# Odd-quad context join re-sourced from the SBUF copy, its semaphore waits re-drawn, and row-tiled warm-up matmuls added to the opening score loop

A Trainium2 kernel in raw Bass, reviewed for correctness before it was run.

## The reference

~~~python
import numpy as np
import jax
import jax.numpy as jnp
def _softmax(x, axis=-1):
    return jax.nn.softmax(x, axis=axis)
def _gelu(x):
    return jax.nn.gelu(x, approximate=True)
def _silu(x):
    return jax.nn.silu(x)
def _sigmoid(x):
    return jax.nn.sigmoid(x)
def _layernorm(x, axis=-1, eps=1e-05):
    m = jnp.mean(x, axis=axis, keepdims=True)
    v = jnp.var(x, axis=axis, keepdims=True)
    return (x - m) / jnp.sqrt(v + eps)
def _scatter_add(tgt, idx, src, axis=0):
    return tgt.at[idx].add(src)
def _segment_sum(src, seg, n):
    return jax.ops.segment_sum(src, seg, n)
kernel_name = 'mk_xattn_ffn_d1_seqx_r4_b64dce'
def setup_inputs(seed: int=0):
    np.random.seed(seed)
    _w = jnp.asarray
    def _rec_inputs():
        import jax
        import jax.numpy as jnp
        _rk = jax.random.key(seed)
        x = -0.0002928 + 1 * jax.random.normal(jax.random.fold_in(_rk, 1), (8, 512, 256), jnp.float32)
        _lenS = 512 - jax.random.randint(jax.random.fold_in(_rk, 7), (8,), 0, max(1, 512 // 4) + 1, jnp.int32)
        _lenS2 = 512 - jax.random.randint(jax.random.fold_in(_rk, 8), (8,), 0, max(1, 512 // 4) + 1, jnp.int32)
        _ctx_1024P = jax.random.normal(jax.random.fold_in(_rk, 11), (8, 16, 256), jnp.float32)
        _ctx_1024c = jax.random.dirichlet(jax.random.fold_in(_rk, 511), 0.3 * jnp.ones((16,), jnp.float32), (8, 512))
        _ctx_1024t = jnp.einsum('bsk,bkd->bsd', _ctx_1024c, _ctx_1024P)
        _ctx_1024t = _ctx_1024t * jax.lax.rsqrt(jnp.mean(jnp.square(_ctx_1024t)) + 1e-12) * 0.953939
        ctx_1024 = -1.39393e-06 + 0.999914 * (_ctx_1024t + 0.3 * jax.random.normal(jax.random.fold_in(_rk, 611), (8, 512, 256), jnp.float32))
        return (x, ctx_1024)
    x, ctx_1024 = _rec_inputs()
    def _L0_xattn_setup():
        import jax, jax.numpy as jnp
        import numpy as np
        import math
        NUM_HEADS = 16
        SIZE = 256
        HEAD_SIZE = SIZE // NUM_HEADS
        B, S = (2, 512)
        def _split_heads(x):
            b, s, _ = x.shape
            return x.reshape(b, s, NUM_HEADS, HEAD_SIZE).transpose(0, 2, 1, 3)
        key = jax.random.key(seed)
        ks = jax.random.split(key, 11)
        sc = 1.0 / math.sqrt(SIZE)
        inp = {'q': jax.random.normal(ks[0], (B, S, SIZE), dtype=jnp.float32), 'k': jax.random.normal(ks[1], (B, S, SIZE), dtype=jnp.float32), 'v': jax.random.normal(ks[2], (B, S, SIZE), dtype=jnp.float32), 'Wq': jax.random.normal(ks[3], (SIZE, SIZE), dtype=jnp.float32) * sc, 'bq': jax.random.normal(ks[4], (SIZE,), dtype=jnp.float32) * sc, 'Wk': jax.random.normal(ks[5], (SIZE, SIZE), dtype=jnp.float32) * sc, 'bk': jax.random.normal(ks[6], (SIZE,), dtype=jnp.float32) * sc, 'Wv': jax.random.normal(ks[7], (SIZE, SIZE), dtype=jnp.float32) * sc, 'bv': jax.random.normal(ks[8], (SIZE,), dtype=jnp.float32) * sc, 'Wo': jax.random.normal(ks[9], (SIZE, SIZE), dtype=jnp.float32) * sc, 'bo': jax.random.normal(ks[10], (SIZE,), dtype=jnp.float32) * sc}
        return inp
    _L0_xattn_all = _L0_xattn_setup()
    _L0_xattn_in = {k: v for k, v in _L0_xattn_all.items() if k in ('Wq', 'bq', 'Wk', 'bk', 'Wv', 'bv', 'Wo', 'bo')}
    del _L0_xattn_all
    def _L0_ffn_setup():
        import jax, jax.numpy as jnp
        import numpy as np
        NUM_GEMMS = 8
        HIDDEN = 256
        INTER = 1024
        key = jax.random.key(seed)
        k_x, k_w1, k_b1, k_w2, k_b2 = jax.random.split(key, 5)
        x = jax.random.normal(k_x, (8, 512, HIDDEN), dtype=jnp.float32)
        s1 = 1.0 / np.sqrt(HIDDEN)
        s2 = 1.0 / np.sqrt(INTER)
        W1 = jax.random.uniform(k_w1, (NUM_GEMMS, INTER, HIDDEN), jnp.float32, -s1, s1)
        b1 = jax.random.uniform(k_b1, (NUM_GEMMS, INTER), jnp.float32, -s1, s1)
        W2 = jax.random.uniform(k_w2, (NUM_GEMMS, HIDDEN, INTER), jnp.float32, -s2, s2)
        b2 = jax.random.uniform(k_b2, (NUM_GEMMS, HIDDEN), jnp.float32, -s2, s2)
        return {'x': x, 'W1': W1, 'b1': b1, 'W2': W2, 'b2': b2}
    _L0_ffn_all = _L0_ffn_setup()
    _L0_ffn_in = {k: v for k, v in _L0_ffn_all.items() if k in ('W1', 'b1', 'W2', 'b2')}
    del _L0_ffn_all
    return {'x': x, 'ctx_1024': ctx_1024, 'L0_xattn_Wq': _L0_xattn_in['Wq'], 'L0_xattn_bq': _L0_xattn_in['bq'], 'L0_xattn_Wk': _L0_xattn_in['Wk'], 'L0_xattn_bk': _L0_xattn_in['bk'], 'L0_xattn_Wv': _L0_xattn_in['Wv'], 'L0_xattn_bv': _L0_xattn_in['bv'], 'L0_xattn_Wo': _L0_xattn_in['Wo'], 'L0_xattn_bo': _L0_xattn_in['bo'], 'L0_ffn_W1': _L0_ffn_in['W1'], 'L0_ffn_b1': _L0_ffn_in['b1'], 'L0_ffn_W2': _L0_ffn_in['W2'], 'L0_ffn_b2': _L0_ffn_in['b2']}
def reference(x, ctx_1024, L0_xattn_Wq, L0_xattn_bq, L0_xattn_Wk, L0_xattn_bk, L0_xattn_Wv, L0_xattn_bv, L0_xattn_Wo, L0_xattn_bo, L0_ffn_W1, L0_ffn_b1, L0_ffn_W2, L0_ffn_b2):
    import jax
    import jax.numpy as jnp
    def _L0_xattn_ref(q, k, v, Wq, bq, Wk, bk, Wv, bv, Wo, bo):
        import jax, jax.numpy as jnp
        import numpy as np
        import math
        NUM_HEADS = 16
        SIZE = 256
        HEAD_SIZE = SIZE // NUM_HEADS
        B, S = (2, 512)
        def _split_heads(x):
            b, s, _ = x.shape
            return x.reshape(b, s, NUM_HEADS, HEAD_SIZE).transpose(0, 2, 1, 3)
        qh = _split_heads(q @ Wq.T + bq) / math.sqrt(HEAD_SIZE)
        kh = _split_heads(k @ Wk.T + bk)
        vh = _split_heads(v @ Wv.T + bv)
        scores = jnp.einsum('bhqd,bhkd->bhqk', qh, kh)
        attn = jax.nn.softmax(scores, axis=-1)
        ctx = jnp.einsum('bhqk,bhkd->bhqd', attn, vh)
        ctx = ctx.transpose(0, 2, 1, 3).reshape(q.shape[0], -1, SIZE)
        return ctx @ Wo.T + bo
    def _L0_ffn_ref(x, W1, b1, W2, b2):
        import jax, jax.numpy as jnp
        import numpy as np
        NUM_GEMMS = 8
        HIDDEN = 256
        INTER = 1024
        orig_shape = x.shape
        token_num = int(np.prod(orig_shape[:-1]))
        m = token_num // NUM_GEMMS
        xg = x.reshape(NUM_GEMMS, m, HIDDEN)
        h1 = jnp.einsum('gmh,goh->gmo', xg, W1) + b1[:, None, :]
        h2 = jnp.einsum('gmo,gho->gmh', h1, W2) + b2[:, None, :]
        return h2.reshape(orig_shape)
    x = x + _L0_xattn_ref(_layernorm(x, axis=-1), ctx_1024, ctx_1024, L0_xattn_Wq, L0_xattn_bq, L0_xattn_Wk, L0_xattn_bk, L0_xattn_Wv, L0_xattn_bv, L0_xattn_Wo, L0_xattn_bo)
    x = x + _L0_ffn_ref(_layernorm(x, axis=-1), L0_ffn_W1, L0_ffn_b1, L0_ffn_W2, L0_ffn_b2)
    return x
_drawn_inputs = setup_inputs
def setup_inputs(seed=0):
    import zlib
    import numpy as np
    out = dict(_drawn_inputs(seed))
    spreads = {}
    factors = {'L0_xattn_bq': 4.595, 'L0_xattn_bk': 8.0, 'L0_ffn_b1': 3.302, 'L0_ffn_b2': 3.791}
    for name, (base, spread) in spreads.items():
        noise = np.random.default_rng([zlib.crc32(name.encode()), seed]).standard_normal(out[name].shape)
        drawn = base * np.exp(spread * noise) if base else spread * noise
        out[name] = jnp.asarray(drawn.astype(out[name].dtype))
    for name, factor in factors.items():
        out[name] = (out[name] * factor).astype(out[name].dtype)
    return out
~~~

## The kernel before

This version failed with a data race:

~~~text
PsumBankConflict: PSUM bank conflict (core 0): DVE READ(pv) and the earlier Activation READ(pv) both use PSUM bank 4, partitions 0-31, and nothing orders them: the earlier instruction is Activation instruction #61 and engine DVE is only synchronized with Activation instructions through #58. Two engines may not access one 2048-byte PSUM bank within the same 32-partition quadrant at the same time, reads included and whether or not their bytes overlap (here partitions 0-127 on Activation and 0-127 on DVE): the bank is one single-ported RAM per partition and the hardware does not arbitrate. On trn2 the NEFF runs to completion and NRT reports TRAINIUM_NC_ERROR_TYPE_PSUM_COLLISION (NRT_EXEC_COMPLETED_WITH_ERR, code 1004), a colliding read can return corrupted data and a colliding Activation or DVE write is mostly dropped; measured for every pairing of a PE write, an Activation read or write and a DVE read or write in one block, clean across quadrants and across banks. Order the two with a semaphore wait, or put them on different banks. (neuron-cc's scheduler fences such pairs, in a pass concourse does not run; Tile serializes the accesses to each PSUM bank.)
Prior Instruction I-4310 : ACT Activation wait:S[pv_done]>=8 out=[dt.float32@odd_sum_set:[[512, 128], [1, 512]]] in=[dt.float32@pv_set:[[512, 128], [1, 512]], 0, 1, 0] func=ActivationFunctionType.Copy  update:S[odd_copied]++1
[cut]
~~~

Parts that the change does not touch are left out, as marked.

~~~python
from contextlib import ExitStack
import concourse.bass as bass
from concourse import mybir
F32 = mybir.dt.float32
F32R = mybir.dt.float32r
ALU = mybir.AluOpType
ACT = mybir.ActivationFunctionType
AX = mybir.AxisListType
P = 128
B = 8
S = 512
D = 256
H = 16
HD = D // H
INTER = 1024
C = S // P
F = D // P
OC = INTER // P
QUADS = H // 4
UNITS = QUADS * 16
LEAD = 28
FIRST_LEAD = 26
EPS = 1e-5
SCALE = float(HD) ** -0.5
SLOTS = ((0, 0), (1, 0), (0, 1))
HALF = 64
KN, KS = HALF - 1, HALF
PAIRS = H // 2
LAST = B - 1
B2_STEPS = 11
WQ, WK, WV, WO = range(4)
SPLITS = ((0, 0), (1, 0), (0, 1))
ST_HEADS = ((0, 0), (0, 1), (1, 0), (1, 1))
NAT_HEADS = ((0, 1), (0, 0), (1, 1), (1, 0))
STACKS = 2 * len(SLOTS) * 16
FIRST_ORDER = ((1, 0), (1, 1), (0, 0), (0, 1))
QK_ORDER = ((1, 0), (0, 0), (1, 1), (0, 1))
FIRST_BANKS = (0, 1, 5, 6)
FIRST_XT_BANKS = (3, 4)
FIRST_V_BANKS = (2, 7)
CHAIN = (("qk", 0), ("qk", 1), ("qk", 2), ("qk", 3), ("wo", 0), ("wo", 1), ("v", 0), ("v", 1))
LINKS = len(CHAIN)
CHAIN_BANKS = (2, 0, 1, 2, 0, 1, 2, 0)
QK_BANKS, WO_BANKS, V_BANKS = CHAIN_BANKS[:4], CHAIN_BANKS[4:6], CHAIN_BANKS[6:]
YT_BANKS = (1, 2)
Z_BANKS = (1, 2)
W21_BANKS = (0, 1)
MAXT_BANKS = (2, 1, 2, 0)
CHAIN_UNITS = ((2, 2, 3, 3, 4, 4), (5, 6, 7, 7, 7, 8), (10, 10, 11, 11, 11, 12), (14, 15, 15, 15, 15, 15), (18, 19, 19, 19, 19, 20), (21, 22, 22, 23, 24, 24), (27, 27, 27, 27, 28, 28), (29, 30, 30, 31, 31, 31), (34, 34, 35, 35, 36, 36))
YT_UNITS = (36, 36, 36, 36, 38, 38, 39, 39)
Z_UNITS = (43, 43, 43, 43, 47, 47, 47, 48)
W21_UNITS = (51, 51, 52, 52, 52, 53, 55, 55, 59, 59, 60, 63, 63, 63, 63, 66)
LAST_W21_UNITS = (50, 50, 51, 52, 55, 55, 55, 57, 60, 60, 60, 61, 61, 62, 63, 63)
MAXT_UNITS = ((54, 55), (6, 7), (23, 24), (39, 40))
PV_AT = 1
ODD_AT = (35, 1)
JOIN_AT = (35, 1)
EVEN_AT = (19, 49)
MASK_AT = (29, 60)
HI_AT = (8, 13, 17, 20)
LO_AT = (9, 15, 19, 21)
W21_HI_AT = 2
W21_LO_AT = 3
ATTN_AT = (51, 15)
NORM_AT = 33
YT_HI_AT = 39
YT_LO_AT = 40
X_SPLIT_AT = 47
CTX_SPLIT_AT = 45
STATS_AT = 13
INVERT_AT = (43, 7)
MAX_AT = (57, 9, 24, 43)
Y_AT = (25, 28)
V_AT = (33, 36)
OUT_AT = (49, 53)
LAST_ST = 44
LAST_WO_BANKS = (4, 5, 6, 2)
LAST_SUMS_BANK, LAST_INV_BANK = 3, 7
LAST_YT_BANKS = (4, 5)
LAST_Z_BANKS = (0, 1, 3, 7)
LAST_WARM_BANK = 3
def xattn_ffn(nc, x, xT, ctxT, wqT, bq, wkT, bk, wvT, bv, woT, bo, w1, b1, w2T, b2, out):
    with ExitStack() as stack:
        def sb(name, shape, dt=F32):
            return stack.enter_context(nc.sbuf_tensor(name, shape, dt))
        def pb(name):
            return stack.enter_context(nc.psum_tensor(name, [P, S], F32))
        def sem(name):
            return stack.enter_context(nc.semaphore(name))
        ident = sb("ident", [P, P])
        ones = sb("ones", [P, P])
        pick = sb("pick", [P, 4, 2])
        half_lo = sb("half_lo", [P, 1])
        half_hi = sb("half_hi", [P, 1])
        neg_half = sb("neg_half", [P, C])
        w_hi = sb("w_hi", [P, 4, F, D], F32R)
# ... lines 97 to 126 left out
        probs = [sb(f"probs{i}", [P, 4, S]) for i in range(2)]
        even_ctx = sb("even_ctx", [P, S])
        even_sum = sb("even_sum", [P, S])
        pair_ctx = sb("pair_ctx", [P, S])
        odd_sum = sb("odd_sum", [P, S])
        sums = sb("sums", [P, 32])
        inv_small = sb("inv_small", [P, 32])
# ... lines 134 to 145 left out
        inv_dram = nc.dram_tensor("inv_dram", (4, 2, S), F32, kind="Internal").ap()
        ln_dram = nc.dram_tensor("ln_dram", (2, S), F32, kind="Internal").ap()
        w_in = probs[0][:, :, :].rearrange("p w (f d) -> p w f d", f=F)
        st_bank = [pb("st0"), pb("st1")]
        nat_bank = [pb("nat0"), pb("nat1")]
        pv_bank = pb("pv")
        misc = [pb("misc0"), pb("misc1"), pb("misc2")]
        misc += st_bank + nat_bank + [pv_bank]
        const_qk = sem("const_qk")
        const_in = sem("const_in")
# ... lines 156 to 170 left out
        nat_done = sem("nat_done")
        pv_done = sem("pv_done")
        maxT_done = sem("maxT_done")
        xT_done = sem("xT_done")
# ... lines 175 to 207 left out
        even_masked = sem("even_masked")
        odd_copied = sem("odd_copied")
        b2_ready = sem("b2_ready")
        w21_ready = sem("w21_ready")
# ... lines 212 to 214 left out
        v_ready = sem("v_ready")
        odd_out = sem("odd_out")
        recip_ready = sem("recip_ready")
        y_ready = sem("y_ready")
# ... lines 219 to 258 left out
        CONSTS_QK = 4 * 16
        CONSTS = 4 * 16
# ... lines 261 to 267 left out
        def turns(eng, turn):
            turn(0, False, True, True)
            turn(1, True, True, True)
            with eng.Fori(2, B - 2) as b:
                turn(b, True, True, True)
            turn(B - 2, True, True, False)
            turn(B - 1, True, False, False)
        block = stack.enter_context(nc.Block())
        @block.sync
        def _(sp):
# ... lines 278 to 309 left out
            def stack_quad(b, g, order=QK_ORDER):
                wait_apart(sp, st_done, UNITS * (b - 1) + 16 * g + 16)
                rows = slice(64 * (g % 2), 64 * (g % 2) + 64)
                for which, dst in ((1, ks), (0, qs)):
                    wait_apart(sp, lo_ready, 4 * b + order.index((which, g // 2)) + 1)
                    for s, halves in enumerate(SLOTS):
                        src = (hi, lo)[halves[which]]
                        sp.dma_start(dst[s:P:4, 2 * g:2 * g + 2, :].bitcast(F32),
                                     src[rows, which, g // 2, :].bitcast(F32)).then_inc(stacked[g], 16)
            def store_max(b, g):
                wait_apart(sp, max_ready, 4 * b + g + 1)
# ... lines 321 to 328 left out
            def gather_sums(b, pair):
                n = 2 * b + pair
                wait_apart(sp, even_out, n + 1)
                wait_apart(sp, odd_copied, n + 1)
                wait_apart(sp, recip_ready, n)
                sp.dma_start(sums[0:64, :], even_sum[16:P:32, :]).then_inc(sums_in, 16)
                sp.dma_start(sums[64:P, :], odd_sum[0:P:32, :]).then_inc(sums_in, 16)
            def save_inverse(b, pair):
                n = 2 * b + pair
# ... lines 338 to 393 left out
            load_w(WK, wkT, const_qk)
            sp.dma_start(bqk[:, 1, :], bk).then_inc(const_qk, 16)
            load_w(WQ, wqT, const_qk)
            sp.dma_start(bq_in[:, :], bq).then_inc(const_qk, 16)
            load_w(WV, wvT, const_in)
            sp.dma_start(bv_all[:, 0, :], bv.partition_broadcast(P)).then_inc(const_in, 16)
            sp.dma_start(bo_all[:, :], bo.partition_broadcast(P)).then_inc(const_in, 16)
            load_w(WO, woT, const_in)
            load_xT(1)
            sp.wait_ge(dve_set, 3)
            sp.dma_start(ks[KN:P:HALF, :, :].bitcast(F32), ones[0:64, :]).then_inc(ones_in, 16)
            sp.wait_ge(norm_ready[0], 4)
            load_x(1)
            sp.wait_ge(rows_set, 1)
            for g in range(QUADS):
                if g == 3:
                    load_ctx(1)
                    store_max(0, 0)
                stack_quad(0, g, FIRST_ORDER)
                if g == 1:
                    save_ln(1)
                    spread_ln(1)
            load_ffn(0, 0)
            load_ffn(0, 1)
            load_bias(0)
            turns(sp, turn)
            store_out(LAST, 0)
            store_out(LAST, 1)
            sp.wait_ge(stored, 32 * B)
        @block.tensor
        def _(pe):
            mm = nc.tensor.matmul
            def rows(t):
                return slice(HALF * t, HALF * t + HALF)
            def stay_warm(n, bank):
                for _ in range(n):
                    mm(misc[bank][:, 0:P], ones[:, :], ident[:, :], start=True, stop=True)
            def nat(b, n, bank=None):
                g, c, (jj, jp) = n // 16, n % 16 // 4, NAT_HEADS[n % 4]
                own = slice(HALF * jp, HALF * jp + KN)
                if n % 16 == 0:
                    wait(pe, stacked[g], STACKS * (b + 1))
                wait(pe, max_done, UNITS * b + n - (1 if bank is None else 2))
                mm((nat_of(n) if bank is None else bank)[:, :], qs[own, 2 * g + jj, c * P:(c + 1) * P],
                   ks[own, 2 * g + jj, :], start=True, stop=True).then_inc(nat_done, 1)
            def st(b, u, prep):
                g, kc, (jj, jp) = u // 16, u % 16 // 4, ST_HEADS[u % 4]
                if u % 16 == 0:
                    wait(pe, max_rows, 16 * (4 * b + g + 1))
                if not prep and u == LAST_ST + 2:
                    wait(pe, max_done, UNITS * B)
                wait(pe, exp_done, UNITS * b + u - (3 if not prep and u >= LAST_ST + 2 else 1))
                mm(st_of(u, prep)[:, :], ks[rows(jp), 2 * g + jj, kc * P:(kc + 1) * P], qs[rows(jp), 2 * g + jj, :],
                   start=True, stop=True).then_inc(st_done, 1)
            def pv(b, n):
                g, kc = n // 4, n % 4
                if kc == 0:
                    wait(pe, v_stacked, 4 * b + g + 1)
                    pair = 2 * b + g // 2
                    if g % 2:
                        wait(pe, even_out, pair + 1)
                    else:
                        wait(pe, odd_copied, pair)
                        wait(pe, odd_out, pair)
                wait(pe, exp_done, UNITS * b + 4 * n + 4)
                for j in range(4):
                    last = mm(pv_bank[32 * j:32 * j + 32, :], vs[:, kc, 4 * g + j, :],
                              probs[n % 2][:, j, :], start=(kc == 0), stop=(kc == 3),
                              tile_position=(0, 32 * j), skip_group_check=True)
                last.then_inc(pv_done, 1)
            def product(dst, left, right, start=True, stop=True):
                for n, (i, j) in enumerate(SPLITS):
                    last = mm(dst, left[i], right[j], start=start and n == 0, stop=stop and n == 2)
                return last
            def halves(pair, *index):
                return [t[index] for t in pair]
            ALL = slice(None)
            def transposeT(bank, f):
                for c in range(C):
                    last = nc.tensor.transpose(misc[bank][:, c * P:(c + 1) * P],
                                               normed[:, c, f * P:(f + 1) * P], ident[:, :])
                return last
            def first_qk(i, bank):
                which, m = FIRST_ORDER[i]
                src, w = ((xT_hi, xT_lo), WQ) if which == 0 else ((ctx_hi, ctx_lo), WK)
                for f in range(F):
                    last = product(misc[bank][:, :], halves((w_hi, w_lo), ALL, w, f, slice(m * P, (m + 1) * P)),
                                   halves(src, ALL, f, ALL), start=(f == 0), stop=(f == F - 1))
                last.then_inc(qk_first, 1)
            def first_v(c, bank):
                for f in range(F):
                    last = product(misc[bank][:, (c % 2) * D:(c % 2 + 1) * D],
                                   halves((ctx_hi, ctx_lo), ALL, f, slice(c * P, (c + 1) * P)),
                                   halves((w_hi, w_lo), ALL, WV, f, ALL), start=(f == 0), stop=(f == F - 1))
                return last
            def wo_part(dst, c, f):
                return product(dst, halves((attnT_hi, attnT_lo), ALL, f, slice(c * P, (c + 1) * P)),
                               halves((w_hi, w_lo), ALL, WO, f, ALL), start=(f == 0), stop=(f == F - 1))
            def z_part(dst, c, f, start):
                return product(dst, halves((normedT_hi, normedT_lo), ALL, f, slice(c * P, (c + 1) * P)),
                               halves((w21_hi, w21_lo), ALL, f, ALL), start=start, stop=(f == F - 1))
            def qk_product(i, t, n):
                which, m = QK_ORDER[i]
                src, w = ((xT_hi, xT_lo), WQ) if which == 0 else ((ctx_hi, ctx_lo), WK)
                f, (left, right) = n // 3, SPLITS[n % 3]
                last = mm(misc[QK_BANKS[i]][:, :], (w_hi, w_lo)[left][rows(t), w, f, m * P:(m + 1) * P],
                          src[right][rows(t), f, :], start=(t == 0 and n == 0), stop=(t == 1 and n == 5),
                          skip_group_check=True)
                if n == 5:
                    last.then_inc(qk_done if t else qk_half, 1)
            def half_product(bank, half, t, n, left, right, first=0):
                f, cc, (i, j) = n // 6, n // 3 % 2, SPLITS[n % 3]
                c = 2 * half + cc
                return mm(misc[bank][:, cc * D:(cc + 1) * D], left[i][rows(t), f, c * P:(c + 1) * P],
                          right[j][rows(t), f, :], start=(t == first and n == 0), stop=(t != first and n >= 9),
                          skip_group_check=True)
            def v_product(half, t, n):
                last = half_product(V_BANKS[half], half, t, n, (ctx_hi, ctx_lo), (w_hi[:, WV], w_lo[:, WV]))
# ... lines 512 to 581 left out
            def yT_step(b, n):
# ... lines 583 to 585 left out
                for t in range(2):
                    f = t ^ phase
                    last = nc.tensor.transpose(misc[YT_BANKS[f]][:, c * P + HALF * t:c * P + HALF * t + HALF],
                                               normed[rows(t), c, f * P:(f + 1) * P], ident[rows(t), rows(t)])
                if c == C - 1:
                    last.then_inc(yT_done if phase else yT_half, 1)
            def maxT_half(b, g, t):
                if t:
                    wait_apart(pe, maxT_first, 4 * b + g)
                last = nc.tensor.transpose(misc[MAXT_BANKS[g]][:, HALF * t:HALF * t + HALF],
                                           neg_max[rows(t), g % 2, :], ident[rows(t), rows(t)])
                last.then_inc(maxT_done if t else maxT_first, 1)
            def w21_step(b, n, with_b2):
# ... lines 599 to 601 left out
                for t in range(2):
                    f = t ^ phase
                    last = mm(misc[W21_BANKS[f]][:, 0:D], w1_in[rows(t), o, f * P:(f + 1) * P], w2_in[rows(t), o, :],
                              start=(n == 0), stop=(n == 2 * OC - 1), skip_group_check=True)
                if o == OC - 1 and with_b2:
                    if phase == 0:
                        wait(pe, b2_part_ready, b + 1)
                    last = mm(misc[W21_BANKS[0]][:, D:2 * D], ones[rows(phase), :], b2_part[rows(phase), 0, :],
                              start=False, stop=(phase == 1), skip_group_check=True)
                if o == OC - 1:
                    last.then_inc(w21_done if phase else w21_half, 1)
# ... lines 613 to 620 left out
            def jobs(b, u, post, prep):
                for n, at in enumerate(W21_UNITS):
                    if post and at == UNITS + u:
                        w21_step(b - 1, n, True)
                for t, at in enumerate(MAXT_UNITS[1]):
                    if at == u:
# ... lines 627 to 676 left out
                            wait_apart(pe, max_done, UNITS * (b + 1) + 16)
                        maxT_half(b + 1, 0, t)
            def turn(b, post, prep, load):
                for u in range(UNITS):
                    st(b, u, prep)
                    for row, n in nats_of(b, u, post, prep):
                        nat(row, n)
                    if u % 4 == PV_AT:
                        if u > 4:
                            pv(b, u // 4 - 1)
                        elif post:
                            pv(b - 1, 15)
                    jobs(b, u, post, prep)
            pe.wait_ge(pool_set, 3)
            pe.wait_ge(dve_set, 2)
            stay_warm(24, 7)
            pe.wait_ge(ctx_ready, 1)
            pe.wait_ge(w_ready, 1)
            first_qk(0, FIRST_BANKS[0])
            pe.wait_ge(norm_ready[0], 4)
            for f in range(F):
                transposeT(FIRST_XT_BANKS[f], f).then_inc(xT_done, 1)
            first_qk(1, FIRST_BANKS[1])
            pe.wait_ge(first_xT, 2)
            pe.wait_ge(w_ready, 2)
            for i in (2, 3):
                first_qk(i, FIRST_BANKS[i])
            pe.wait_ge(w_ready, 3)
            for c in range(C):
                last = first_v(c, FIRST_V_BANKS[c // 2])
                if c % 2:
                    last.then_inc(v_done, 1)
            pe.wait_ge(lo_ready, 4)
            pe.wait_ge(dve_set, 6)
            pe.wait_ge(v_ready, 2)
            for n in range(FIRST_LEAD):
                nat(0, n, first_nat_of(n))
                if n == 17:
                    wait(pe, max_done, 16)
                    nc.tensor.transpose(misc[0][:, 0:P], neg_max[:, 0, :], ident[:, :]).then_inc(maxT_done, 1)
            pe.wait_ge(rows_set, 2)
            pe.wait_ge(ones_in, 16)
            turns(pe, turn)
            pv(LAST, 15)
            pe.wait_ge(last_comb, 1)
            pe.wait_ge(exp_done, UNITS * B)
            for c in range(C):
                last = mm(misc[LAST_SUMS_BANK][:, 8 * c:8 * c + 8], odd_sum[:, c * P:(c + 1) * P],
                          pick[:, :, :].rearrange("p j t -> p (j t)"), start=True, stop=True)
            last.then_inc(last_sums, 1)
            pe.wait_ge(attn_ready, 2 * LAST + 1)
            pe.wait_ge(max_done, UNITS * B)
            pe.wait_ge(out_ready, 2 * LAST)
            for c in range(C):
                wo_part(misc[LAST_WO_BANKS[c]][:, 0:D], c, 0)
            pe.wait_ge(last_recip, 1)
            for c in range(C):
                last = mm(misc[LAST_INV_BANK][:, c * P:(c + 1) * P],
                          even_sum[:, c * P:(c + 1) * P], ident[:, :], start=True, stop=True)
            last.then_inc(last_inv, 1)
            pe.wait_ge(odd_out, 2 * B)
            stay_warm(10, LAST_WARM_BANK)
            pe.wait_ge(last_attn, 1)
            for c in range(C):
                wo_part(misc[LAST_WO_BANKS[c]][:, 0:D], c, 1).then_inc(last_wo, 1)
            pe.wait_ge(b2_part_ready, B)
            pe.wait_ge(w21_ready, B)
            for c in range(C):
                mm(misc[LAST_Z_BANKS[c]][:, 0:D], ones[:, :], b2_part[:, 0, :], start=True, stop=False)
            pe.wait_ge(last_y, C)
            stay_warm(15, LAST_YT_BANKS[0])
            pe.wait_ge(norm_ready[1], 4 * LAST + 1)
            pe.wait_ge(last_norm, 3)
            for f in range(F):
                transposeT(LAST_YT_BANKS[f], f).then_inc(yT_done, 1)
            stay_warm(6, 6)
            for c in range(C):
                for f in range(F):
# ... lines 755 to 759 left out
        def _(act):
            def exp(b, u, prep):
                kc, j = u // 4, u % 4
                wait(act, st_done, UNITS * b + u + 1)
                if j == 0:
                    wait(act, pv_done, 16 * b + kc - 1)
                act.activation(probs[kc % 2][:, j, :], st_of(u, prep)[:, :], ACT.Exp).then_inc(exp_done, 1)
            def first_xT_copy(f):
                act.wait_ge(xT_done, f + 1)
                act.activation(xT_hi[:, f, :], misc[FIRST_XT_BANKS[f]][:, :], ACT.Copy).then_inc(first_xT_hi, 1)
            def yT_copy(b, f):
                wait(act, yT_done, b + 1)
                wait(act, z_done, b)
                act.activation(normedT_hi[:, f, :], misc[YT_BANKS[f]][:, :], ACT.Copy).then_inc(yT_hi, 1)
            def first_hi_half(i):
                which, m = FIRST_ORDER[i]
                act.wait_ge(qk_first, i + 1)
                act.activation(hi[:, which, m, :], misc[FIRST_BANKS[i]][:, :], ACT.Identity,
                               bias=bqk[:, which, m:m + 1]).then_inc(hi_ready, 1)
            def hi_half(b, i):
                which, m = QK_ORDER[i]
                wait(act, qk_done, 4 * (b - 1) + i + 1)
                for g in (2 * m, 2 * m + 1):
                    wait(act, stacked[g], STACKS * b)
                act.activation(hi[:, which, m, :], misc[QK_BANKS[i]][:, :], ACT.Identity,
                               bias=bqk[:, which, m:m + 1]).then_inc(hi_ready, 1)
            def even_quad(b, pair):
                n = 2 * b + pair
                wait(act, pv_done, 16 * b + 8 * pair + 4)
                wait(act, sums_in, 32 * n)
                act.activation(even_sum[:, :], pv_bank[:, :], ACT.Copy).then_inc(even_out, 1)
            def mask_even(b, pair):
                n = 2 * b + pair
                wait(act, even_out, n + 1)
                wait(act, odd_out, n)
                act.activation(even_ctx[:, :], even_sum[:, :], ACT.Copy,
                               scale=half_lo[:, 0:1]).then_inc(even_masked, 1)
            def odd_quad(b, pair):
                n = 2 * b + pair
                wait(act, pv_done, 16 * b + 8 * pair + 8)
                wait(act, sums_in, 32 * n)
                act.activation(odd_sum[:, :], pv_bank[:, :], ACT.Copy).then_inc(odd_copied, 1)
            def normalise(which, b, src, c0, c1):
                wait(act, rstd_ready[which], b + 1)
                for c in range(c0, c1):
                    act.activation(normed[:, c, :], src[:, c, :], ACT.Identity, bias=shift[which][:, c:c + 1],
                                   scale=rstd[which][:, c:c + 1]).then_inc(norm_ready[which], 1)
            def b2_copy(b):
                wait(act, w21_done, b + 1)
                wait(act, yb_ready, b)
                act.activation(b2_all[:, :], misc[W21_BANKS[0]][:, D:2 * D], ACT.Copy).then_inc(b2_ready, 1)
            def w21_copy(b, f):
                wait(act, w21_done, b + 1)
                wait(act, z_done, b)
                act.activation(w21_hi[:, f, :], misc[W21_BANKS[f]][:, 0:D], ACT.Copy).then_inc(w21_hi_ready, 1)
            def ctx_split(b):
                wait(act, ctx_loaded, 16 * (b + 1))
                wait(act, v_done, 2 * b)
                wait(act, qk_done, 4 * (b - 1))
                act.activation(ctx_hi[:, :, :], ctx_in[:, :, :], ACT.Copy).then_inc(ctx_hi_ready, 1)
            def x_split(b):
                wait(act, xn_ready, b)
                wait(act, qk_done, 4 * (b - 1))
                act.activation(xT_hi[:, :, :], xT_in[:, :, :], ACT.Copy).then_inc(xT_hi_ready, 1)
            def attn_split(b, pair):
                n = 2 * b + pair
                wait(act, divided, n + 1)
                wait(act, wo_done, 2 * b)
                act.activation(attnT_hi[:, pair, :], pair_ctx[:, :], ACT.Copy).then_inc(attn_hi_ready, 1)
            def turn(b, post, prep, load):
                for u in range(UNITS):
                    exp(b, u, prep)
                    if post:
                        if u == ODD_AT[1]:
                            odd_quad(b - 1, 1)
                        if u == W21_HI_AT:
                            w21_copy(b - 1, 0)
                        if u == W21_HI_AT + 1:
                            b2_copy(b - 1)
# ... lines 839 to 848 left out
                    if not prep and u == 57:
                        wait(act, sums_in, 32 * (2 * b + 1))
                        wait(act, odd_out, 2 * b + 1)
                        act.activation(odd_sum[:, :], even_sum[:, :], ACT.Copy,
                                       scale=half_hi[:, 0:1]).then_inc(last_even, 1)
                    if u == ODD_AT[0]:
                        odd_quad(b, 0)
# ... lines 856 to 901 left out
        def _(dve):
            def row_max(b, n, bank=None):
                g = n // 16
                wait(dve, nat_done, UNITS * b + n + 1)
                if n % 16 == 0:
                    wait(dve, maxT_done, 4 * b + g - 1)
                jj, jp = NAT_HEADS[n % 4]
                at = 8 * jp + 4 * jj + n % 16 // 4
                dve.tensor_reduce(neg_max[:, g % 2, at:at + 1], (nat_of(n) if bank is None else bank)[:, :], AX.X, ALU.max,
                                  negate=True).then_inc(max_done, 1)
            def max_halves(b, g):
                wait(dve, maxT_done, 4 * b + g + 1)
# ... lines 914 to 923 left out
                    dve.bn_aggr(mean_var[which][:, c, :], stats[which][:, c, :]).then_inc(aggr_done[which], 1)
            def lo_part(b, i, order, bank):
                which, m = order[i]
                wait(dve, hi_ready, 4 * b + i + 1)
                dve.scalar_tensor_tensor(lo[:, which, m, :], misc[bank][:, :], bqk[:, which, m:m + 1],
                                         hi[:, which, m, :].bitcast(F32), ALU.add,
                                         ALU.subtract).then_inc(lo_ready, 1)
            def rest(dst, src, hi_part, done):
                dve.tensor_tensor(dst, src, hi_part.bitcast(F32), ALU.subtract).then_inc(done, 1)
            def first_xT_rest(f):
                dve.wait_ge(first_xT_hi, f + 1)
                rest(xT_lo[:, f, :], misc[FIRST_XT_BANKS[f]][:, :], xT_hi[:, f, :], first_xT)
            def yT_rest(b, f, bank):
                wait(dve, yT_hi, 2 * b + f + 1)
                wait(dve, z_done, b)
                rest(normedT_lo[:, f, :], misc[bank][:, :], normedT_hi[:, f, :], yT_ready)
            def w21_rest(b, f):
                wait(dve, w21_hi_ready, 2 * b + f + 1)
                if f == 0 and (not isinstance(b, int) or b != LAST):
                    wait(dve, b2_ready, b + 1)
                wait(dve, z_done, b)
                last = dve.tensor_tensor(w21_lo[:, f, :], misc[W21_BANKS[f]][:, 0:D], w21_hi[:, f, :].bitcast(F32),
                                         ALU.subtract)
                if f:
                    last.then_inc(w21_ready, 1)
            def w_rest(w):
                wait(dve, w_hi_ready, (WK, WQ, WV, WO).index(w) + 1)
                dve.scalar_tensor_tensor(w_lo[:, w], w_in[:, w], SCALE if w == WQ else 1.0,
                                         w_hi[:, w].bitcast(F32), ALU.mult, ALU.subtract).then_inc(w_ready, 1)
            def v_copy(b, half, bank):
                wait(dve, v_done, 2 * b + half + 1)
                wait(dve, v_stacked, 4 * b)
                dve.tensor_tensor(v_nat[:, 2 * half:2 * half + 2, :],
                                  misc[bank][:, :].rearrange("p (c d) -> p c d", c=2), bv_all[:, :, :].to_broadcast([P, 2, D]),
                                  ALU.add).then_inc(v_ready, 1)
            def join(b, pair):
                n = 2 * b + pair
                wait(dve, pv_done, 16 * b + 8 * pair + 8)
                wait(dve, even_masked, n + 1)
                wait(dve, attn_ready, n)
                dve.scalar_tensor_tensor(pair_ctx[:, :], pv_bank[:, :], half_hi[:, 0:1], even_ctx[:, :],
                                         ALU.mult, ALU.add).then_inc(odd_out, 1)
            def invert(b, pair):
                n = 2 * b + pair
                wait_apart(dve, sums_in, 32 * n + 32)
                wait_apart(dve, inv_saved, 32 * n)
                dve.reciprocal(inv_small[:, :], sums[:, :]).then_inc(recip_ready, 1)
            def y_half(b, half, bank):
                wait(dve, wo_done, 2 * b + half + 1)
                wait(dve, xbo_ready, b + 1)
                dve.tensor_tensor(y[:, 2 * half:2 * half + 2, :],
                                  misc[bank][:, :].rearrange("p (c d) -> p c d", c=2),
                                  y[:, 2 * half:2 * half + 2, :], ALU.add).then_inc(y_ready, 1)
                wait(dve, y_ready, 2 * b + half + 1)
                statistics(1, b, y, 2 * half, 2 * half + 2)
            def out_half(b, half, bank):
                wait(dve, z_done, b + 1)
                wait(dve, yb_ready, b + 1)
                dve.tensor_tensor(y[:, 2 * half:2 * half + 2, :],
                                  misc[bank][:, :].rearrange("p (c d) -> p c d", c=2),
                                  y[:, 2 * half:2 * half + 2, :], ALU.add).then_inc(out_ready, 1)
            def turn(b, post, prep, load):
                for u in range(UNITS):
                    for row, n in nats_of(b, u, post, prep):
                        row_max(row, n)
                    if load:
                        if u == STATS_AT:
                            wait(dve, x_loaded, 16 * (b + 3))
                        if u in (STATS_AT, STATS_AT + 1):
                            c = 2 * (u - STATS_AT)
                            statistics(0, b + 2, x_in, c, c + 2)
                        if u == STATS_AT + 2:
                            aggregate(0, b + 2)
                    if post:
                        if u == JOIN_AT[1]:
                            join(b - 1, 1)
                        if u == INVERT_AT[1]:
                            invert(b - 1, 1)
# ... lines 1002 to 1010 left out
                    if post:
# ... lines 1012 to 1014 left out
                        if u == Y_AT[1] + 1:
                            aggregate(1, b - 1)
                    if u == JOIN_AT[0]:
                        join(b, 0)
                    if prep and u in V_AT:
# ... lines 1020 to 1033 left out
            dve.memset(neg_max[:, :, :], 0.0).then_inc(dve_set, 1)
            dve.memset(ones[:, :], 1.0).then_inc(dve_set, 1)
            dve.memset(ks[:, :, :].bitcast(F32), 0.0).then_inc(dve_set, 1)
            dve.wait_ge(pool_set, 3)
            halves = ident[:, :].rearrange("p (j h d) -> p h j d", j=4, h=2)
            dve.tensor_reduce(half_lo[:, :], halves[:, 0], AX.XY, ALU.add).then_inc(dve_set, 1)
            dve.tensor_reduce(half_hi[:, :], halves[:, 1], AX.XY, ALU.add).then_inc(dve_set, 1)
            dve.wait_ge(x_loaded, 16)
            statistics(0, 0, x_in, 0, 4)
# ... lines 1043 to 1068 left out
            turns(dve, turn)
            dve.wait_ge(pv_done, 16 * B)
            dve.wait_ge(last_even, 1)
            dve.scalar_tensor_tensor(odd_sum[:, :], pv_bank[:, :], half_lo[:, 0:1], odd_sum[:, :],
                                     ALU.mult, ALU.add).then_inc(last_comb, 1)
            dve.wait_ge(even_masked, 2 * B)
            dve.wait_ge(attn_ready, 2 * LAST + 1)
            dve.scalar_tensor_tensor(pair_ctx[:, :], pv_bank[:, :], half_hi[:, 0:1], even_ctx[:, :],
                                     ALU.mult, ALU.add).then_inc(odd_out, 1)
            dve.wait_ge(last_sums, 1)
            dve.wait_ge(inv_saved, 32 * (2 * LAST + 1))
# ... lines 1080 to 1085 left out
            dve.wait_ge(last_inv, 1)
            dve.wait_ge(odd_out, 2 * B)
            dve.wait_ge(wo_done, 2 * LAST)
            dve.tensor_tensor(pair_ctx[:, :], pair_ctx[:, :], misc[LAST_INV_BANK][:, :],
                              ALU.mult).then_inc(divided, 1)
            dve.wait_ge(attn_hi_ready, 2 * B)
            rest(attnT_lo[:, 1, :], pair_ctx[:, :], attnT_hi[:, 1, :], last_attn)
            dve.wait_ge(xbo_ready, B)
            dve.wait_ge(aggr_done[1], 4 * LAST)
# ... lines 1095 to 1114 left out
        def _(pool):
# ... lines 1116 to 1133 left out
            def v_stack(b, g):
                wait(pool, v_ready, 2 * b + 2)
                wait_apart(pool, pv_done, 16 * (b - 1) + 4 * g + 4)
                at = 16 * (g % 2)
                pool.tensor_copy(vs[:, :, 4 * g:4 * g + 4, at:at + 16],
                                 v_nat[:, :, 64 * g:64 * g + 64].rearrange("p c (h d) -> p c h d", h=4))\
                    .then_inc(v_stacked, 1)
            def divide(b, pair):
                n = 2 * b + pair
                wait(pool, inv_ready, 16 * n + 16)
                wait(pool, odd_out, n + 1)
                pool.tensor_tensor(pair_ctx[:, :], pair_ctx[:, :], inv_sum[:, :], ALU.mult).then_inc(divided, 1)
            def attn_rest(b, pair):
                n = 2 * b + pair
                wait(pool, attn_hi_ready, n + 1)
                pool.tensor_tensor(attnT_lo[:, pair, :], pair_ctx[:, :], attnT_hi[:, pair, :].bitcast(F32),
                                   ALU.subtract).then_inc(attn_ready, 1)
            def ctx_rest(b):
# ... lines 1152 to 1197 left out
            def turn(b, post, prep, load):
# ... lines 1199 to 1219 left out
                add_bo(b)
            pool.memset(ident[:, :], 0.0).then_inc(pool_set, 1)
            pool.memset(neg_half[:, :], -0.5).then_inc(pool_set, 1)
            pool.wait_ge(pool_set, 1)
            pool.affine_select(out=ident[:, :], in_=ident[:, :], compare_op=ALU.not_equal, fill=1.0, base=0,
                               pattern=[[-1, P]], channel_multiplier=1).then_inc(pool_set, 1)
            pool.wait_ge(pool_set, 3)
# ... lines 1227 to 1241 left out
def kernel(**inputs):
# ... lines 1243 to 1269 left out
    args = [nc.dram_tensor(k, v.shape, mybir.dt.from_np(v.dtype), kind="ExternalInput").ap()
            for k, v in arrays.items()]
    args.append(nc.dram_tensor("out", (B, S, D), F32, kind="ExternalOutput").ap())
# ... lines 1273 to 1276 left out
~~~

## The change

The odd-quad result in `pv_bank` is now read by one engine only. ScalarE copies it to `odd_sum`, and VectorE's `join` builds `pair_ctx` from that copy, so TensorE can refill the bank as soon as `odd_copied` arrives. `join` moves slightly later in the schedule, and `odd_quad` waits for `odd_out` before it overwrites `odd_sum`. In the opening, small half-array matmuls into the idle score banks fill the gaps between the first `nat` products so that the PE clock stays up.

~~~diff
--- before.py
+++ after.py
@@ -53,9 +53,9 @@
 LAST_W21_UNITS = (50, 50, 51, 52, 55, 55, 55, 57, 60, 60, 60, 61, 61, 62, 63, 63)
 MAXT_UNITS = ((54, 55), (6, 7), (23, 24), (39, 40))
 PV_AT = 1
 ODD_AT = (35, 1)
-JOIN_AT = (35, 1)
+JOIN_AT = (37, 2)
 EVEN_AT = (19, 49)
 MASK_AT = (29, 60)
 HI_AT = (8, 13, 17, 20)
 LO_AT = (9, 15, 19, 21)
@@ -427,8 +427,10 @@
                 return slice(HALF * t, HALF * t + HALF)
             def stay_warm(n, bank):
                 for _ in range(n):
                     mm(misc[bank][:, 0:P], ones[:, :], ident[:, :], start=True, stop=True)
+            def warm_half(t):
+                mm(misc[FIRST_XT_BANKS[t]][:, 0:P], ones[rows(t), :], ident[rows(t), :], start=True, stop=True)
             def nat(b, n, bank=None):
                 g, c, (jj, jp) = n // 16, n % 16 // 4, NAT_HEADS[n % 4]
                 own = slice(HALF * jp, HALF * jp + KN)
                 if n % 16 == 0:
@@ -453,9 +455,8 @@
                     if g % 2:
                         wait(pe, even_out, pair + 1)
                     else:
                         wait(pe, odd_copied, pair)
-                        wait(pe, odd_out, pair)
                 wait(pe, exp_done, UNITS * b + 4 * n + 4)
                 for j in range(4):
                     last = mm(pv_bank[32 * j:32 * j + 32, :], vs[:, kc, 4 * g + j, :],
                               probs[n % 2][:, j, :], start=(kc == 0), stop=(kc == 3),
@@ -710,11 +711,17 @@
             pe.wait_ge(dve_set, 6)
             pe.wait_ge(v_ready, 2)
             for n in range(FIRST_LEAD):
                 nat(0, n, first_nat_of(n))
+                warm_half(1 - NAT_HEADS[n % 4][1])
+                warm_half(0)
+                warm_half(1)
                 if n == 17:
                     wait(pe, max_done, 16)
                     nc.tensor.transpose(misc[0][:, 0:P], neg_max[:, 0, :], ident[:, :]).then_inc(maxT_done, 1)
+            for _ in range(6):
+                warm_half(0)
+                warm_half(1)
             pe.wait_ge(rows_set, 2)
             pe.wait_ge(ones_in, 16)
             turns(pe, turn)
             pv(LAST, 15)
@@ -797,8 +804,9 @@
             def odd_quad(b, pair):
                 n = 2 * b + pair
                 wait(act, pv_done, 16 * b + 8 * pair + 8)
                 wait(act, sums_in, 32 * n)
+                wait(act, odd_out, n)
                 act.activation(odd_sum[:, :], pv_bank[:, :], ACT.Copy).then_inc(odd_copied, 1)
             def normalise(which, b, src, c0, c1):
                 wait(act, rstd_ready[which], b + 1)
                 for c in range(c0, c1):
@@ -957,12 +965,12 @@
                                   misc[bank][:, :].rearrange("p (c d) -> p c d", c=2), bv_all[:, :, :].to_broadcast([P, 2, D]),
                                   ALU.add).then_inc(v_ready, 1)
             def join(b, pair):
                 n = 2 * b + pair
-                wait(dve, pv_done, 16 * b + 8 * pair + 8)
+                wait(dve, odd_copied, n + 1)
                 wait(dve, even_masked, n + 1)
                 wait(dve, attn_ready, n)
-                dve.scalar_tensor_tensor(pair_ctx[:, :], pv_bank[:, :], half_hi[:, 0:1], even_ctx[:, :],
+                dve.scalar_tensor_tensor(pair_ctx[:, :], odd_sum[:, :], half_hi[:, 0:1], even_ctx[:, :],
                                          ALU.mult, ALU.add).then_inc(odd_out, 1)
             def invert(b, pair):
                 n = 2 * b + pair
                 wait_apart(dve, sums_in, 32 * n + 32)
~~~

## The check

The check is the build for the chip, then a run in the instruction-level simulator with its race detector on. The run must end, and the outputs must be finite and agree with the reference within bounds. The ways it can end:

A. it passes
B. a data race: two accesses to the same memory (SBUF, PSUM or DRAM) that nothing orders, a PSUM bank conflict among them
C. a semaphore race: a wait that different increments can meet, or an increment or clear that is not ordered with a wait and can change what the wait sees
D. deadlock or hang: instructions wait on each other for ever, whether the build finds the cycle, the simulator stops, or the run times out
E. NaN or inf turns up in an output or on the way
F. wrong values: finite, but they differ from the reference by more than the check allows
G. a read of memory that was never written or still holds another tile's data, or an access out of bounds
H. the build refuses the kernel: no space, an operand or instruction that the hardware rules do not allow, or a check of the builder such as low-precision accumulation
I. the chip stops the program with an error

## The review, before the run

**PV bank.** The old failure was two engines reading bank `pv` with nothing ordering them. The Trainium skill's PSUM page counts read against read in one bank and quadrant as a collision.
- `join` now reads `odd_sum[:, :]`. In the steady state the bank has TensorE as writer and ScalarE as reader (`even_quad`, `odd_quad`).
- An odd `g` waits `even_out >= pair + 1`. An even `g` waits `odd_copied >= pair`, so the previous pair's copy is finished. Dropping `wait(pe, odd_out, pair)` is right because VectorE no longer reads the bank there.
- After the turns, VectorE still reads `pv_bank` twice, behind `pv_done >= 16 * B`. ScalarE's last read is `even_quad(7, 1)`. It precedes the last four PV groups through `even_out`, and no `odd_quad(7, 1)` exists.

**`odd_sum`.**
- Read after write: `join` n waits `odd_copied >= n + 1`.
- Overwrite against `join`: `odd_quad` n waits `odd_out >= n`, so join n-1 is done. `mask_even`, earlier on ScalarE, already waits for the same count.
- Overwrite against the gather DMA: `sums_in >= 32 * n` is two DMAs of 16 for each of n gathers. Gather n cannot fill the count early, because it needs `odd_copied >= n + 1`.
- The special write at u = 57 of the last turn waits `sums_in >= 32 * (2b + 1)` and `odd_out >= 2b + 1`, which covers both readers of `odd_quad(7, 0)`.

**`pair_ctx`, `even_ctx`.** `attn_ready >= n` and `odd_out >= n` still guard them. The removed `pv_done` wait is implied through ScalarE.

**Counts.** `odd_out` receives 15 joins plus the closing one, which is 16 = `2 * B`. `odd_copied` reaches 15, and the largest PE wait, pair 15, needs 15.

**Deadlock.**
- Pair 0: PE issues `pv(b, 7)` at u = 33. ScalarE copies at u = 35 after exp 35, whose `st` needs no join. `pv(b, 8)` at u = 37 waits for that copy. VectorE joins at u = 37, after row maxima whose `nat` precedes the PV work on PE.
- Pair 1: `pv(b-1, 15)` and `odd_quad` fall at u = 1 and the join at u = 2. `odd_quad` needs `join(b-1, 0)`, a turn earlier. No cycle appears.

**Lost PE-to-VectorE ordering.** The removed wait might have ordered something else. While `nat` products run, each waits on `max_done`, which covers VectorE up to about two units earlier. In the last turn they run out near u = 35, but reuse of the score banks has `wait(pe, max_done, UNITS * B)`. The yT and Z banks follow data that VectorE produced after its earlier reads.

**Warm matmuls.**
- `misc[3]` and `misc[4]` are `st0` and `st1`. Their earlier readers finish before `pe.wait_ge(first_xT, 2)`. ScalarE's reads are covered because VectorE waited on `first_xT_hi`.
- Row tile 0 writes only bank 3 and row tile 1 only bank 4. This respects the skill's PSUM rule that different row tiles may not write one bank together. `st` alternates `rows(jp)` in the same sense.
- The next reader is `exp(0, 0)`, behind `st_done`; PE completes in order, and `st` overwrites with `start=True`.
- `ones` and `ident` are ready by `dve_set >= 2` and `pool_set >= 3`. Shapes are 64×128 by 64×128 into 128×128 fp32.

**Operands and numerics.** The fp32 Copy is exact. Both `join` inputs and `half_hi` start at partition 0. `odd_sum` is written in full before use.

**Least trusted place.** `first_nat_of` is not shown. Its `n - 2` wait implies three rotating banks, and a third bank equal to `st0` or `st1` would race with the warm writes. `st0` is unlikely, because `st(0, 0)` would already have overwritten it with row maximum 23 possibly still in flight. `st1` cannot be excluded from the shown lines, though the `pv` bank or a misc bank is the natural choice. The rest of the schedule beyond the old failure point is also unproven by that run.

Chances: A 0.80, B 0.11, C 0.01, D 0.03, E 0.01, F 0.02, G 0.01, H 0.01, I 0.00.

Forecast: A

## The result

The version passed the check. It also gave the right result on a Trainium2 chip.

## Why

**The PV bank.** The earlier run stopped on `DVE READ(pv) and the earlier Activation READ(pv)`, both behind `pv_done` and with no wait that orders one after the other. The printed ScalarE instruction writes `odd_sum_set` from `pv_set` behind `S[pv_done]>=8`, which matches `odd_quad` of the first pair. `join` now takes `odd_sum[:, :]` and waits `wait(dve, odd_copied, n + 1)`, so within the turns VectorE no longer touches that bank.

Of the bank's readers, the refill then has to wait only for ScalarE. `pv(b, 7)` is emitted on TensorE at u = 33 and `odd_quad(b, 0)` follows on ScalarE at u = 35. `pv(b, 8)` at u = 37 waits `wait(pe, odd_copied, pair)` with pair = 2b + 1. The two halves of the edit belong together. With the `odd_out` wait gone from `pv` and `join` still reading `pv_bank`, TensorE could overwrite the bank under VectorE (not run).

**The closing reads.** After the turns VectorE still reads `pv_bank` under that name twice, behind `dve.wait_ge(pv_done, 16 * B)`. It later reads the same bank as `misc[LAST_INV_BANK]`, behind `last_inv`. `pv` of the last odd `g` waits `even_out >= pair + 1`, so ScalarE's last `even_quad` comes before the last four PV groups. A closing wait on a smaller count could have let the first two reads overlap TensorE's last PV writes (not run).

**`odd_sum` as an input of `join`.** Within the turns the buffer now has two readers besides its writer: the gather DMA and `join`. `odd_quad` waits `sums_in >= 32 * n` for the first and `odd_out >= n` for the second. The copy at u = 57 of the last turn waits `32 * (2 * b + 1)` and `2 * b + 1`, which covers pair n = 14.

With `odd_copied >= n` in `join`, VectorE could have read the previous pair's copy or a copy in progress (not run). The new `odd_out` wait may be redundant: `mask_even` carries the same wait, and `MASK_AT` is 29 and 60 against `ODD_AT` 35 and 1. No run of the new `join` leaves it out.

**Counts and progress.** `odd_quad` runs eight times for pair 0 and seven for pair 1, so `odd_copied` ends at 15. The largest `pv` wait on it is 15, for pair 15 (`g` = 2 at b = 7), and the largest `join` wait is also 15. `odd_out` gets 15 joins and the closing increment, which meets `odd_out >= 2 * B`. The wait of `odd_quad` on `join` looks back one pair: `join(b, 0)` stands at u = 37, and `odd_quad(b, 1)` stands at u = 1 of the next turn. There is no cycle.

**The warm-up matmuls.** `FIRST_XT_BANKS` is `(3, 4)`, which is `st0` and `st1` after `misc += st_bank + nat_bank + [pv_bank]`. Their earlier readers are finished at `pe.wait_ge(first_xT, 2)`, ScalarE's included, because VectorE waited on `first_xT_hi`. `warm_half(t)` picks both its rows and its bank by `t`, so the two row tiles never share a bank through these writes. `st` later overwrites with `start=True`. A single bank for both halves would have put two row tiles on one bank (not run).

**Not settled.** `first_nat_of` and `st_of` are not printed, so it rests on the results alone that no early row maximum reads bank 3 or 4 and that `st` keeps each row tile on its bank. The join change and the warm-up matmuls arrived together. No run separates them, though only the join change touches the reported conflict.

## On a chip

The right result on a Trainium2 chip adds to the simulator pass, but neither shows that the added half-array matmuls keep the PE clock up, which is their purpose. The Trainium skill's page "TensorE: Matmul & The Clock Gate" ties that clock to a free-running activity window, so it takes a timing on the chip, and none is shown.

## The review in hindsight

The forecast was right. The deciding step was "`join` now reads `odd_sum[:, :]`. In the steady state the bank has TensorE as writer and ScalarE as reader", followed by the check that the refill at an even `g` can drop its `odd_out` wait and that `odd_out` protects `odd_sum`. It also found the two VectorE reads named `pv_bank` that remain after the turns and closed them with `pv_done >= 16 * B` and `even_out`.

There are two small flaws. "VectorE still reads `pv_bank` twice" counts the reads under that name: `LAST_INV_BANK` is 7, the same bank, and VectorE reads it again behind `last_inv`. "`st` alternates `rows(jp)` in the same sense" says more than `ST_HEADS` shows, because the bank comes from `st_of`.

The least trusted place, the bank behind `first_nat_of`, turned out to do no harm.

## What to carry to other kernels

When two engines read one PSUM bank behind the same wait, one mend is to let one engine copy it to SBUF and the other read the copy behind the copy's own semaphore. Then go over every wait on both buffers: the bank's refill may wait for less, and the copy's overwrite must wait for its new reader. Look for reads of the old source outside the main loop, such as a closing sequence, and under other names of the same bank, and check them separately. For filler matmuls on row tiles, check that each row tile keeps its own bank and that the bank's earlier readers are finished.
